# Reordering of the start-up loads, projection and key products, of the first head's leftover row sums, and of the last unit's tail

A Trainium2 kernel in raw Bass, reviewed for correctness before it was run.

## The reference

~~~python
import numpy as np
import jax
import jax.numpy as jnp
def _softmax(x, axis=-1):
    return jax.nn.softmax(x, axis=axis)
def _gelu(x):
    return jax.nn.gelu(x, approximate=True)
def _silu(x):
    return jax.nn.silu(x)
def _sigmoid(x):
    return jax.nn.sigmoid(x)
def _layernorm(x, axis=-1, eps=1e-05):
    m = jnp.mean(x, axis=axis, keepdims=True)
    v = jnp.var(x, axis=axis, keepdims=True)
    return (x - m) / jnp.sqrt(v + eps)
def _scatter_add(tgt, idx, src, axis=0):
    return tgt.at[idx].add(src)
def _segment_sum(src, seg, n):
    return jax.ops.segment_sum(src, seg, n)
kernel_name = 'mk_adj_ffn_d1_adj_r2_6849b8'
def setup_inputs(seed: int=0):
    np.random.seed(seed)
    _w = jnp.asarray
    def _rec_inputs():
        import jax
        import jax.numpy as jnp
        _gk = jax.random.key(seed)
        x = -0.0002928 + 1 * jax.random.normal(jax.random.fold_in(_gk, 1), (8, 1024, 128), jnp.float32)
        _a = jax.random.bernoulli(jax.random.fold_in(_gk, 2), 0.0078125, (1024, 1024))
        _a = jnp.logical_or(_a, jnp.swapaxes(_a, -1, -2))
        _a = jnp.logical_or(_a, jnp.eye(1024, dtype=bool))
        adj = _a.astype(jnp.int32)
        return (x, adj)
    x, adj = _rec_inputs()
    def _L0_gnn_setup():
        import jax, jax.numpy as jnp
        import numpy as np
        ALPHA = 0.2
        key = jax.random.key(seed)
        k1, k2, k3, k4 = jax.random.split(key, 4)
        B, N, Din, Dout = (8, 1024, 128, 128)
        h = jax.random.normal(k1, (B, N, Din), dtype=jnp.float32)
        adj = jax.random.randint(k2, (N, N), 0, 2, dtype=jnp.int32)
        w_bound = float(np.sqrt(6.0 / (Din + Dout)))
        a_bound = float(np.sqrt(6.0 / (2 * Dout + 1)))
        W = jax.random.uniform(k3, (Din, Dout), dtype=jnp.float32, minval=-w_bound, maxval=w_bound)
        a = jax.random.uniform(k4, (2 * Dout, 1), dtype=jnp.float32, minval=-a_bound, maxval=a_bound)
        return {'h': h, 'adj': adj, 'W': W, 'a': a}
    _L0_gnn_all = _L0_gnn_setup()
    _L0_gnn_in = {k: v for k, v in _L0_gnn_all.items() if k in ('W', 'a')}
    del _L0_gnn_all
    def _L0_ffn_setup():
        import jax, jax.numpy as jnp
        import numpy as np
        DIM = 128
        HEADS = 8
        NUM_KEYS = 128
        NUM_KV = NUM_KEYS ** 2
        PK_TOPK = 16
        FINAL_TOPK = 16
        DIM_KEY = DIM // 2
        P = 2
        def _pk(x, Wq_pk, pk_keys):
            b, n, _ = x.shape
            q = (x @ Wq_pk).reshape(b, n, P, HEADS, DIM_KEY).transpose(2, 0, 1, 3, 4)
            sim = jnp.einsum('pbnhd,pkhd->pbnhk', q, pk_keys)
            scores, idx = jax.lax.top_k(sim, PK_TOPK)
            idx0 = idx[0]
            idx1 = idx[1] * NUM_KEYS
            index = (idx0[..., :, None] + idx1[..., None, :]).reshape(b, n, HEADS, PK_TOPK * PK_TOPK)
            score = (scores[0][..., :, None] + scores[1][..., None, :]).reshape(b, n, HEADS, PK_TOPK * PK_TOPK)
            final_scores, pk_idx = jax.lax.top_k(score, FINAL_TOPK)
            final_indices = jnp.take_along_axis(index, pk_idx, axis=-1)
            final_scores = jax.nn.softmax(final_scores, axis=-1)
            return (final_scores, final_indices)
        key = jax.random.key(seed)
        ks = jax.random.split(key, 7)
        b, n = (2, 512)
        std = 0.02
        x = jax.random.normal(ks[0], (b, n, DIM), dtype=jnp.float32)
        Wq_pk = jax.random.normal(ks[1], (DIM, P * HEADS * DIM_KEY), dtype=jnp.float32) * std
        pk_keys = jax.random.normal(ks[2], (P, NUM_KEYS, HEADS, DIM_KEY), dtype=jnp.float32) * std
        Wq = jax.random.normal(ks[3], (DIM, HEADS * DIM), dtype=jnp.float32) * std
        keys_table = jax.random.normal(ks[4], (NUM_KV * HEADS, DIM), dtype=jnp.float32) * std
        values_table = jax.random.normal(ks[5], (NUM_KV * HEADS, DIM), dtype=jnp.float32) * std
        Wo = jax.random.normal(ks[6], (DIM * HEADS, DIM), dtype=jnp.float32) * std
        return {'x': x, 'Wq_pk': Wq_pk, 'pk_keys': pk_keys, 'Wq': Wq, 'keys_table': keys_table, 'values_table': values_table, 'Wo': Wo}
    _L0_ffn_all = _L0_ffn_setup()
    _L0_ffn_in = {k: v for k, v in _L0_ffn_all.items() if k in ('Wq_pk', 'pk_keys', 'Wq', 'keys_table', 'values_table', 'Wo')}
    del _L0_ffn_all
    return {'x': x, 'adj': adj, 'L0_gnn_W': _L0_gnn_in['W'], 'L0_gnn_a': _L0_gnn_in['a'], 'L0_ffn_Wq_pk': _L0_ffn_in['Wq_pk'], 'L0_ffn_pk_keys': _L0_ffn_in['pk_keys'], 'L0_ffn_Wq': _L0_ffn_in['Wq'], 'L0_ffn_keys_table': _L0_ffn_in['keys_table'], 'L0_ffn_values_table': _L0_ffn_in['values_table'], 'L0_ffn_Wo': _L0_ffn_in['Wo']}
def reference(x, adj, L0_gnn_W, L0_gnn_a, L0_ffn_Wq_pk, L0_ffn_pk_keys, L0_ffn_Wq, L0_ffn_keys_table, L0_ffn_values_table, L0_ffn_Wo):
    import jax
    import jax.numpy as jnp
    def _L0_gnn_ref(h, adj, W, a):
        import jax, jax.numpy as jnp
        import numpy as np
        ALPHA = 0.2
        Wh = jnp.matmul(h, W)
        D = W.shape[1]
        e_src = jnp.matmul(Wh, a[:D])
        e_dst = jnp.matmul(Wh, a[D:])
        e = e_src + jnp.swapaxes(e_dst, 1, 2)
        e = jnp.where(e > 0, e, ALPHA * e)
        mask = (adj > 0)[None, :, :]
        e = jnp.where(mask, e, -jnp.inf)
        alpha_w = jax.nn.softmax(e, axis=-1)
        h_prime = jnp.matmul(alpha_w, Wh)
        return jax.nn.elu(h_prime)
    def _L0_ffn_ref(x, Wq_pk, pk_keys, Wq, keys_table, values_table, Wo):
        import jax, jax.numpy as jnp
        import numpy as np
        DIM = 128
        HEADS = 8
        NUM_KEYS = 128
        NUM_KV = NUM_KEYS ** 2
        PK_TOPK = 16
        FINAL_TOPK = 16
        DIM_KEY = DIM // 2
        P = 2
        def _pk(x, Wq_pk, pk_keys):
            b, n, _ = x.shape
            q = (x @ Wq_pk).reshape(b, n, P, HEADS, DIM_KEY).transpose(2, 0, 1, 3, 4)
            sim = jnp.einsum('pbnhd,pkhd->pbnhk', q, pk_keys)
            scores, idx = jax.lax.top_k(sim, PK_TOPK)
            idx0 = idx[0]
            idx1 = idx[1] * NUM_KEYS
            index = (idx0[..., :, None] + idx1[..., None, :]).reshape(b, n, HEADS, PK_TOPK * PK_TOPK)
            score = (scores[0][..., :, None] + scores[1][..., None, :]).reshape(b, n, HEADS, PK_TOPK * PK_TOPK)
            final_scores, pk_idx = jax.lax.top_k(score, FINAL_TOPK)
            final_indices = jnp.take_along_axis(index, pk_idx, axis=-1)
            final_scores = jax.nn.softmax(final_scores, axis=-1)
            return (final_scores, final_indices)
        b, n, d = x.shape
        q = (x @ Wq).reshape(b, n, HEADS, DIM) * DIM ** (-0.5)
        kv_scores, indices = _pk(x, Wq_pk, pk_keys)
        offsets = jnp.arange(HEADS, dtype=indices.dtype) * NUM_KV
        ind = indices + offsets[None, None, :, None]
        k = jnp.einsum('bnhk,bnhkd->bnhd', kv_scores, keys_table[ind])
        v = jnp.einsum('bnhk,bnhkd->bnhd', kv_scores, values_table[ind])
        sim = jnp.einsum('bihd,bjhd->bhij', q, k)
        neg = -jnp.finfo(sim.dtype).max
        causal = jnp.tril(jnp.ones((n, n), dtype=bool))
        sim = jnp.where(causal, sim, neg)
        attn = jax.nn.softmax(sim, axis=-1)
        out = jnp.einsum('bhij,bjhd->bhid', attn, v)
        out = out.transpose(0, 2, 1, 3).reshape(b, n, HEADS * DIM)
        return out @ Wo
    x = x + _L0_gnn_ref(_layernorm(x, axis=-1), adj, L0_gnn_W, L0_gnn_a)
    x = x + _L0_ffn_ref(_layernorm(x, axis=-1), L0_ffn_Wq_pk, L0_ffn_pk_keys, L0_ffn_Wq, L0_ffn_keys_table, L0_ffn_values_table, L0_ffn_Wo)
    return x
_drawn_inputs = setup_inputs
def setup_inputs(seed=0):
    import zlib
    import numpy as np
    out = dict(_drawn_inputs(seed))
    spreads = {}
    factors = {'L0_ffn_Wq_pk': 8.0,
     'L0_ffn_pk_keys': 8.0,
     'L0_ffn_Wq': 64.0,
     'L0_ffn_keys_table': 64.0,
     'L0_ffn_values_table': 8.0,
     'L0_ffn_Wo': 8.0}
    for name, (base, spread) in spreads.items():
        noise = np.random.default_rng([zlib.crc32(name.encode()), seed]).standard_normal(out[name].shape)
        drawn = base * np.exp(spread * noise) if base else spread * noise
        out[name] = jnp.asarray(drawn.astype(out[name].dtype))
    for name, factor in factors.items():
        out[name] = (out[name] * factor).astype(out[name].dtype)
    return out
~~~

## The kernel before

This version passed the check below.

Parts that the change does not touch are left out, as marked.

~~~python
import itertools
from contextlib import ExitStack
import concourse.bass as bass
from concourse import mybir
ALU = mybir.AluOpType
ACT = mybir.ActivationFunctionType
F32 = mybir.dt.float32
BF16 = mybir.dt.bfloat16
I32 = mybir.dt.int32
U32 = mybir.dt.uint32
U8 = mybir.dt.uint8
AX_X = mybir.AxisListType.X
P = 128
BATCH = 8
N = 1024
TILES = N // P
HEADS = 8
DK = 64
TOPK = 16
NUM_KV = P * P
KV = 2 * P
KV_BYTES = 4 * KV
RING = 4
UNITS = TILES
PE_ROWS = 8
EPS = 1e-5
ALPHA = 0.2
EDGE = 256
LEAD = 2
SUMMED = UNITS - LEAD
SETS = (1, 6, 0, 4, 3)
SP_ORDER = (0, 4, 1)
SP_STOP = {0: P, 4: 96, 1: P}
SP_FIRST_ORDER = (2, 0, 4, 1)
NEAR_BEGIN = {1: 2, 4: 4, 5: 3}
NEAR_PARTS = {1: ((2, 0, (20, 16)),), 2: ((2, 36, (20, 16)),), 3: ((2, 72, (20, 16)),),
              4: ((2, 108, (20,)), (4, 96, (16,))),
              5: ((3, 0, (20, 16)),), 6: ((3, 36, (20, 16)),), 7: ((3, 72, (20, 16)),),
              0: ((3, 108, (20,)), (4, 112, (16,)))}
ACT_BEGINS = tuple(NEAR_BEGIN.values())
FIRST_SETS = (3, 4)
FIRST_UNITS = (4, 5, 6, 7)
TURNING = 8
TURNED = 8
SUMMING = 8
FAR_ROW = TOPK - 1
LOADED = 32
BIG = 1e30
TAKEN = -3e38
STAIRS = [(0, 1, 16), (1, 1, 8), (2, 2, 5), (4, 4, 3), (8, 8, 1)]
CAND = sum(i * j for _, i, j in STAIRS)
def gat_and_product_key_attention(nc, x, adj, W, WT, a, WqpkT, keysT, Wq, table, Wo, out):
    with ExitStack() as ctx:
        def sb(name, shape, dt=F32):
            return ctx.enter_context(nc.sbuf_tensor(name, shape, dt))
        def bank(name, shape):
            return ctx.enter_context(nc.psum_tensor(name, shape, F32))
        def sem(name):
            return ctx.enter_context(nc.semaphore(name))
# ... lines 60 to 130 left out
        ps_o = bank("ps_o", [P, 2, P])
        pw_ps = ps_w[:, 0:KV]
        wh_ps = ps_w[:, KV:KV + P + 1]
        ps_sim = ps_v[:, 0, :]
        ps_part = ps_v[:, 1, :]
        oT_ps = ps_o[:, 0, :]
        y_ps = ps_o[:, 1, :]
        w_dma = sem("w_dma")
        in_dma = sem("in_dma")
        adj_dma = sem("adj_dma")
        x_dma = sem("x_dma")
        out_dma = sem("out_dma")
        pe_rows_dma = [sem(f"pe_rows_dma{t}") for t in range(UNITS)]
        dve_rows_dma = [sem(f"dve_rows_dma{t}") for t in range(UNITS)]
        far_row_dma = [sem(f"far_row_dma{t}") for t in SETS]
        far_dma = [sem(f"far_dma{t}") for t in SETS]
        consts = sem("consts")
        dve_step = sem("dve_step")
        a_ready = sem("a_ready")
# ... lines 150 to 205 left out
        def made(t):
            return kv[:, t, :] if t else kv_first[:]
        def gathered(n, t):
            return n * (TOPK - PE_ROWS - (t in SETS)) * 16 + (TOPK - PE_ROWS) * 16
        HALVES = [1 + (t >= 4) for t in range(TILES)]
        HALVES_ALL = sum(HALVES)
        def halves(n, t):
            return n * HALVES_ALL + sum(HALVES[:t])
        wpk_t = ring[0:DK, 0, :, :].rearrange("p a b -> p (a b)")[:, 0:2 * HEADS * P] \
            .rearrange("p (m n) -> p m n", n=P)
        keys_t = ring[0:DK, 1, :, :].rearrange("p a b -> p (a b)")[:, 0:2 * HEADS * P] \
            .rearrange("p (m n) -> p m n", n=P)
        block = ctx.enter_context(nc.Block())
        @block.sync
        def _(sp):
            sp.dma_start(xin[:], x[0].rearrange("(t p) d -> p t d", p=P)).then_inc(x_dma, 16)
            sp.dma_start(w_t[:], WT).then_inc(w_dma, 16)
            sp.dma_start(a_sb[:], a).then_inc(w_dma, 16)
            sp.dma_start(w_ext[:, 0:P], W).then_inc(w_dma, 16)
            sp.dma_start(mask[:].bitcast(I32), adj.rearrange("(t p) n -> p t n", p=P)).then_inc(adj_dma, 16)
            sp.dma_start(wpk_t, WqpkT).then_inc(in_dma, 16)
            sp.dma_start(keys_t, keysT).then_inc(in_dma, 16)
            sp.dma_start(wq[:], Wq.rearrange("p (h n) -> p h n", h=HEADS)).then_inc(in_dma, 16)
            sp.dma_start(wo[:], Wo.rearrange("(h p) n -> p h n", p=P)).then_inc(in_dma, 16)
            def stores(b):
                for t in range(TILES):
                    sp.wait_ge(y_added, b * HEADS * UNITS + (HEADS - 1) * UNITS + t + 1)
                    sp.sem_inc(sp_mark, 1)
                    src = acc[:, bass.ds(b % 2, 1), t * P:(t + 1) * P].rearrange("p o n -> p (o n)")
                    dst_ = out[bass.ds(b, 1), t * P:(t + 1) * P, :].rearrange("o p n -> (o p) n")
                    sp.dma_start(dst_, src).then_inc(out_dma, 16)
            def load(b):
                sp.wait_ge(g_xn, b * TILES)
                sp.sem_inc(sp_mark, 1)
                sp.dma_start(xin[:], x[bass.ds(b, 1)].rearrange("o (t p) d -> (o p) t d", p=P)) \
                    .then_inc(x_dma, 16)
            def far_begin(n, i):
                sp.wait_ge(idx_ready, n * UNITS + SETS[i] + 1)
                sp.sem_inc(sp_mark, 1)
                with nc.allow_non_contiguous_dma(reason="one table address of each token"):
                    sp.dma_start(far_row[0:1, i, :], far_at[:, i:i + 1]).then_inc(far_row_dma[i], 16)
            def far_fetch(n, i, following=None):
                sp.wait_ge(far_row_dma[i], n * 16)
                sp.sem_inc(sp_mark, 1)
                if not (isinstance(n, int) and n == 1):
                    sp.wait_ge(rows_summed, (n - 1) * UNITS + SETS[i] + 1)
                    sp.sem_inc(sp_mark, 1)
                stop = SP_STOP.get(i, P)
# ... lines 254 to 290 left out
            stores(BATCH - 1)
            sp.wait_ge(out_dma, BATCH * TILES * 16)
        @block.gpsimd
        def _(pool):
            nc.gpsimd.memset(ident[:], 0.0).then_inc(consts, 1)
            nc.gpsimd.memset(causal[:], 0.0).then_inc(consts, 1)
            nc.gpsimd.iota(rank_u[:], pattern=[[1, CAND]], base=0, channel_multiplier=0).then_inc(consts, 1)
# ... lines 298 to 302 left out
            nc.gpsimd.affine_select(out=causal[:], in_=causal[:], compare_op=ALU.is_ge, fill=-BIG,
                                    base=0, pattern=[[-1, P]], channel_multiplier=1).then_inc(consts, 1)
            def gathers(t, first=False):
                for k in range(TOPK if first or t not in SETS else FAR_ROW):
                    pool.indirect_dma_start(
                        out=ring[:, t % RING, k, :], out_offset=None, in_=table,
                        in_offset=bass.IndirectOffsetOnAxis(ap=idx[:, t, k:k + 1], axis=0)) \
                        .then_inc(pe_rows_dma[t] if k < PE_ROWS else dve_rows_dma[t], 16)
            for t in range(UNITS):
                pool.wait_ge(idx_ready, t + 1)
                if t == 0:
                    pool.wait_ge(pk_mm, 4)
                if t >= RING:
                    pool.wait_ge(rows_summed, t - RING + 1)
                gathers(t, True)
            with pool.Fori(1, BATCH * HEADS) as n:
                for t in range(UNITS):
                    pool.wait_ge(idx_ready, n * UNITS + t + 1)
                    pool.wait_ge(rows_summed, n * UNITS + t - RING + 1)
                    pool.sem_inc(pool_mark, 1)
                    gathers(t)
        @block.scalar
        def _(act):
            def projection(bn):
                act.wait_ge(hvar, bn + 1)
                nc.scalar.activation(rstd[:], mv[:, :, 1], ACT.Sqrt).then_inc(hstd, 1)
                for c in range(2):
                    act.wait_ge(hn_tp, 2 * bn + c + 1)
                    nc.scalar.copy(hnT[:, c * 512:(c + 1) * 512], ps_p[:, c, :]).then_inc(hnT_copied, 1)
                for t in range(TILES):
                    act.wait_ge(wh_mm, TILES * bn + t + 1)
                    nc.scalar.copy(wh[:, t, :], ps_p[:, t % 2, 0:P + 1]).then_inc(wh_copied, 1)
                for c in range(2):
                    act.wait_ge(dst_mm, 2 * bn + c + 1)
                    nc.scalar.copy(dst[:, c * 512:(c + 1) * 512], ps_p[:, c, :]).then_inc(dst_copied, 1)
            def graph_exp(g):
                act.wait_ge(g_edge, (g + 1) * (1 + N // EDGE))
                nc.scalar.activation(hn[:], edge[:], ACT.Exp, bias=row[:, R_NM:R_NM + 1],
                                     accum_out=row[:, R_SUM:R_SUM + 1]).then_inc(g_exp, 1)
            def graph_copy(g):
                for c in range(2):
                    act.wait_ge(g_tp, 2 * g + c + 1)
                    nc.scalar.copy(hnT[:, c * 512:(c + 1) * 512], ps_p[:, c, :]).then_inc(g_tp_copied, 1)
            def graph_elu(g):
                act.wait_ge(g_neg, g + 1)
                nc.scalar.activation(hneg[:], hneg[:], ACT.Exp).then_inc(g_elu, 1)
            def graph_sqrt(g):
                act.wait_ge(g_var, g + 1)
                nc.scalar.activation(row[:, R_STD:R_STD + 1], row[:, R_STD:R_STD + 1], ACT.Sqrt).then_inc(g_std, 1)
            def graph_keep(bn, it, g):
                act.wait_ge(g_xnT, g + 1)
                act.sem_inc(act_mark, 1)
                nc.scalar.copy(xnT[:, bass.ds(bn % 2, 1), bass.ds(it * P, P)].rearrange("p o n -> p (o n)"),
                               ps_t[:, 1, :]).then_inc(g_xnT_copied, 1)
            def choose_begin(b, a_unit, t):
                if not isinstance(a_unit, int) or a_unit >= 2:
                    act.wait_ge(q_mm, a_unit - 1)
                act.wait_ge(g_xnT_copied, b * TILES + t + 1)
                act.sem_inc(act_mark, 1)
                nc.scalar.copy(xt[:, t % 2, :],
                               xnT[:, bass.ds(b % 2, 1), t * P:(t + 1) * P].rearrange("p o n -> p (o n)")) \
                    .then_inc(xt_copied, 1)
            def choose_query(a_unit, t):
                act.wait_ge(q_mm, a_unit + 1)
                nc.scalar.mul(qT[:, t * P:(t + 1) * P], ps_t[:, 2, :], float(P) ** -0.5).then_inc(q_copied, 1)
            def choose_softmax(a_unit):
                act.wait_ge(top_ready, a_unit + 1)
                nc.scalar.activation(ew[:], top[:], ACT.Exp, bias=ntop[:, 0:1],
                                     accum_out=ewsum[:, 0:1]).then_inc(exp_top, 1)
            def query_weights(h, heads_done):
                act.wait_ge(q_mm, heads_done * UNITS)
                act.sem_inc(act_mark, 1)
                nc.scalar.copy(wq_cur[:], wq[:, bass.ds(h, 1), :].rearrange("p o n -> p (o n)")) \
                    .then_inc(wq_copied, 1)
            def diagonals(n, t):
                act.wait_ge(pw_mm, n * UNITS + t)
                act.wait_ge(wgt_ready, n * UNITS + t + 1)
                for k in range(PE_ROWS):
                    nc.scalar.mul(diag[:, k, :], ident[:], wgt[:, t, k:k + 1]).then_inc(diag_ready, 1)
            def attend_begin(n, t):
                act.wait_ge(k_tp, n * UNITS + t + 1)
                nc.scalar.copy(kT[:, t * P:(t + 1) * P], ps_t[:, 0, :]).then_inc(k_copied, 1)
            def attend_exp(n, t):
                cols = (t + 1) * P
                act.wait_ge(max_ready, n * UNITS + t + 1)
                nc.scalar.activation(prob[:, 0:cols], ps_s[:, 0:cols], ACT.Exp, bias=nmax[:, 0:1],
                                     accum_out=psum_row[:, 0:1]).then_inc(p_exp, 1)
            def attend_turned(n, t):
                cols = (t + 1) * P
                for c in range(HALVES[t]):
                    m = min(512, cols - 512 * c)
                    act.wait_ge(p_tp, halves(n, t) + c + 1)
                    nc.scalar.copy(probT[:, c * 512:c * 512 + m], ps_p[:, c, 0:m]).then_inc(p_copied, 1)
            def attend_out(n, t):
                act.wait_ge(o_mm, n * UNITS + t + 1)
                nc.scalar.copy(oT[:], oT_ps).then_inc(o_copied, 1)
            def keep_first():
                nc.scalar.copy(kv[:, 0, P:KV], kv_first[:, P:KV]).then_inc(first_kept, 1)
            def near_begin(n, i):
                act.wait_ge(idx_ready, n * UNITS + SETS[i] + 1)
                act.sem_inc(act_mark, 1)
                with nc.allow_non_contiguous_dma(reason="one table address of each token"):
                    act.dma_start(far_row[0:1, i, :], far_at[:, i:i + 1]).then_inc(far_row_dma[i], 16)
            def near_fetch(n, t, first):
                for i, start, loads in NEAR_PARTS[t]:
                    if first and (t not in FIRST_UNITS or i not in FIRST_SETS):
# ... lines 409 to 411 left out
                    if not (isinstance(n, int) and n == 1):
                        act.wait_ge(rows_summed, (n - 1) * UNITS + SETS[i] + 1)
                        act.sem_inc(act_mark, 1)
                    for rows in loads:
# ... lines 416 to 420 left out
                            yield act.dma_start(far[start + j:start + j + 1, i, :].bitcast(U8),
                                                table_bytes[bass.ds(at[j], KV_BYTES)]).then_inc(far_dma[i], 16)
                        start += rows
            def some(fetch, rows):
                for _ in itertools.islice(fetch, rows):
                    pass
            act.wait_ge(aux_mm, 1)
            nc.scalar.copy(w_ext[:, P:P + 1], wh_ps[:, 0:1]).then_inc(aux_copied, 1)
            nc.scalar.copy(w_dst[:], wh_ps[:, 1:P + 1]).then_inc(aux_copied, 1)
            projection(0)
            for g in range(4):
                act.wait_ge(pk_mm, g + 1)
                nc.scalar.copy(pk[:].rearrange("p h s n -> p (h s n)")[:, g * 512:(g + 1) * 512],
                               ps_s[:, g % 2 * 512:(g % 2 + 1) * 512]).then_inc(pk_copied, 1)
            act.wait_ge(in_dma, 4 * 16)
            nc.scalar.copy(wq_cur[:], wq[:, 0, :]).then_inc(wq_copied, 1)
            graph_exp(0)
            graph_copy(0)
            for it in range(TILES):
                if it >= LEAD:
                    diagonals(0, it - LEAD)
                graph_elu(it)
                graph_sqrt(it)
                graph_keep(0, it, it)
                choose_begin(0, it, it)
                choose_query(it, it)
                if it < TILES - 1:
# ... lines 448 to 453 left out
            def head(b, h, n, graph, ahead, first=False):
                if ahead and not first:
                    query_weights((h + 1) % HEADS, n + 1)
                for t in range(UNITS):
# ... lines 458 to 473 left out
                        t1 = (t + 1) % UNITS
                        n1 = n + 1 + (t + 1) // UNITS
                        choose_begin(n1 // HEADS if graph else BATCH - 1, n1 * UNITS + t1, t1)
                    some(fetch, TURNING)
                    if t or not first:
                        attend_turned(*behind)
                    some(fetch, TURNED)
                    if ahead:
                        choose_softmax((n + 1) * UNITS + t)
                    attend_begin(n, t)
                    if t < UNITS - 1:
                        if not first or t + 1 > SUMMED:
                            diagonals(n, t + 1)
                    elif ahead:
                        diagonals(n + 1, 0)
                    some(fetch, SUMMING)
                    if t or not first:
                        attend_out(*behind)
                    if t == 0:
                        keep_first()
                    if ahead:
                        choose_query((n + 1) * UNITS + t, t)
                    if graph and t == 1:
                        graph_exp(g)
                    if graph and t == 2:
                        graph_copy(g)
# ... lines 500 to 517 left out
        def _(pe):
            def projection(bn):
                if not isinstance(bn, int):
                    pe.wait_ge(p_copied, halves((bn - 1) * HEADS, 0) - HALVES[-1])
                elif bn:
                    pe.wait_ge(g_tp_copied, 2 * TILES)
                for c in range(2):
                    pe.wait_ge(hn_ready, TILES * bn + 4 * c + 4)
                    for j in range(4):
                        t = 4 * c + j
                        ins = nc.tensor.transpose(ps_p[:, c, j * P:(j + 1) * P], hn[:, t * P:(t + 1) * P], ident[:])
                    ins.then_inc(hn_tp, 1)
                pe.wait_ge(hnT_copied, 2 * bn + 2)
                if isinstance(bn, int) and bn == 0:
                    pe.wait_ge(aux_copied, 2)
                for t in range(TILES):
                    if t >= 2:
                        pe.wait_ge(wh_copied, TILES * bn + t - 1)
                    nc.tensor.matmul(ps_p[:, t % 2, 0:P + 1], hnT[:, t * P:(t + 1) * P], w_ext[:],
                                     start=True, stop=True).then_inc(wh_mm, 1)
                pe.wait_ge(wh_copied, TILES * (bn + 1))
                for c in range(2):
                    nc.tensor.matmul(ps_p[:, c, :], w_dst[:], hnT[:, c * 512:(c + 1) * 512],
                                     start=True, stop=True).then_inc(dst_mm, 1)
            def graph_transposes(g):
                pe.wait_ge(g_exp, g + 1)
                for c in range(2):
                    for j in range(4):
                        t = 4 * c + j
                        ins = nc.tensor.transpose(ps_p[:, c, j * P:(j + 1) * P], hn[:, t * P:(t + 1) * P], ident[:])
                    ins.then_inc(g_tp, 1)
            def graph_sum(bn, g, place):
                pe.wait_ge(wh_copied, TILES * (bn + 1))
                pe.wait_ge(g_neg, g)
                pe.wait_ge(g_tp_copied, 2 * g + 2)
                for j in range(TILES):
                    ins = nc.tensor.matmul(place[:, 0:P], hnT[:, j * P:(j + 1) * P], wh[:, j, 0:P],
                                           start=(j == 0), stop=(j == TILES - 1))
                ins.then_inc(g_mm, 1)
            def graph_turn(g, queries):
                pe.wait_ge(g_xn, g + 1)
                pe.wait_ge(g_xnT_copied, g)
                pe.wait_ge(q_copied, queries)
                nc.tensor.transpose(ps_t[:, 1, :], xn[:], ident[:]).then_inc(g_xnT, 1)
            def similarities(h, a_unit, t):
                pe.wait_ge(xt_copied, a_unit + 1)
                pe.wait_ge(sim_read, a_unit)
                if isinstance(a_unit, int) and a_unit == 0:
                    pe.wait_ge(pk_copied, 4)
                nc.tensor.matmul(ps_sim, xt[:, t % 2, :],
                                 pk[:, bass.ds(h, 1), :, :].rearrange("p o s n -> p (o s n)"),
                                 start=True, stop=True).then_inc(sim_mm, 1)
            def query(a_unit, t):
                pe.wait_ge(q_copied, a_unit)
                pe.wait_ge(wq_copied, heads_made[0])
                nc.tensor.matmul(ps_t[:, 2, :], wq_cur[:], xt[:, t % 2, :], start=True, stop=True) \
                    .then_inc(q_mm, 1)
            heads_made = [1]
            def weigh(n, t, graph):
                u = n * UNITS + t
                pe.wait_ge(pe_rows_dma[t], (n + 1) * PE_ROWS * 16)
                pe.wait_ge(diag_ready, (u + 1) * PE_ROWS)
                pe.wait_ge(rows_summed, u)
                if t == 4 and graph:
                    pe.wait_ge(g_neg, n + TILES + 1)
                for k in range(PE_ROWS):
                    ins = nc.tensor.matmul(pw_ps, diag[:, k, :], ring[:, t % RING, k, :],
                                           start=(k == 0), stop=(k == PE_ROWS - 1))
                ins.then_inc(pw_mm, 1)
            def turn_keys(n, t):
                u = n * UNITS + t
                pe.wait_ge(rows_summed, u + 1)
                pe.wait_ge(q_copied, min((n + 1) * UNITS + t, BATCH * HEADS * UNITS) if isinstance(n, int)
                           else (n + 1) * UNITS + t)
                if t == 6:
                    pe.wait_ge(g_xnT_copied, graph_rows[0])
                nc.tensor.transpose(ps_t[:, 0, :], made(t)[:, 0:P], ident[:]).then_inc(k_tp, 1)
            def scores(n, t):
                u = n * UNITS + t
                if isinstance(n, int) and u == 0:
                    pe.wait_ge(g_neg, TILES)
                pe.wait_ge(k_copied, u + 1)
                pe.wait_ge(p_exp, u)
                q = qT[:, t * P:(t + 1) * P]
                cols = (t + 1) * P
                for c in range(HALVES[t]):
                    m = min(512, cols - 512 * c)
                    nc.tensor.matmul(ps_s[:, c * 512:c * 512 + m], q, kT[:, c * 512:c * 512 + m],
                                     start=True, stop=(c < HALVES[t] - 1))
                nc.tensor.matmul(ps_s[:, t * P:cols], ident[:], causal[:], start=False, stop=True) \
                    .then_inc(s_mm, 1)
            batch_made = [1]
            def attend_turn(n, t, graph):
                u = n * UNITS + t
                first_unit = isinstance(u, int) and u == 0
                pe.wait_ge(p_exp, u + 1)
                pe.wait_ge(p_copied, halves(n, t))
                if t == 2 and graph:
                    pe.wait_ge(g_tp_copied, graph_rows[0] * 2)
                if t == UNITS - 1 or first_unit:
                    pe.wait_ge(dst_copied, batch_made[0] * 2)
                for c in range(HALVES[t]):
                    for j in range(4 * c, min(4 * c + 4, t + 1)):
                        ins = nc.tensor.transpose(ps_p[:, c, (j % 4) * P:(j % 4 + 1) * P],
                                                  prob[:, j * P:(j + 1) * P], ident[:])
                    ins.then_inc(p_tp, 1)
            def attend_sum(n, t):
                u = n * UNITS + t
                pe.wait_ge(y_added, u)
                pe.wait_ge(p_copied, halves(n, t) + HALVES[t])
                if t == 1:
                    pe.wait_ge(first_kept, n + 1)
                for j in range(t + 1):
                    values = kv[:, j, P:KV] if t else kv_first[:, P:KV]
                    ins = nc.tensor.matmul(oT_ps, values, probT[:, j * P:(j + 1) * P],
                                           start=(j == 0), stop=(j == t))
                ins.then_inc(o_mm, 1)
            def attend_out(h, n, t):
                pe.wait_ge(o_copied, n * UNITS + t + 1)
                nc.tensor.matmul(y_ps, oT[:], wo[:, bass.ds(h, 1), :].rearrange("p o n -> p (o n)"),
                                 start=True, stop=True).then_inc(y_mm, 1)
            graph_rows = [None]
            pe.wait_ge(w_dma, 3 * 16)
            pe.wait_ge(a_ready, 2)
            nc.tensor.matmul(wh_ps, w_t[:], a_ext[:], start=True, stop=True).then_inc(aux_mm, 1)
            pe.wait_ge(consts, 5 + HEADS)
            projection(0)
            pe.wait_ge(in_dma, 4 * 16)
            for g in range(4):
                if g >= 2:
                    pe.wait_ge(pk_copied, g - 1)
                for j in range(4):
                    m = 4 * g + j
                    ins = nc.tensor.matmul(ps_s[:, (4 * (g % 2) + j) * P:(4 * (g % 2) + j + 1) * P],
                                           wpk_t[:, m, :], keys_t[:, m, :], start=True, stop=True)
                ins.then_inc(pk_mm, 1)
            pe.wait_ge(dst_copied, 2)
            graph_transposes(0)
            graph_sum(0, 0, ps_s)
            for it in range(TILES):
                graph_turn(it, it)
                similarities(0, it, it)
                query(it, it)
                if it >= LEAD:
                    weigh(0, it - LEAD, False)
                if it < TILES - 1:
                    graph_transposes(it + 1)
                    graph_sum(0, it + 1, ps_s)
            pe.wait_ge(rows_summed, SUMMED)
            similarities(1, UNITS, 0)
            def head(b, h, n, graph, ahead, first=False):
                heads_made[0] = n + 2
                batch_made[0] = b + 2 if graph else BATCH
                graph_rows[0] = n + TILES + 1 if graph else BATCH * TILES
                for t in range(UNITS):
                    behind = (n, t - 1) if t else (n - 1, UNITS - 1)
                    if not first or t >= SUMMED:
                        weigh(n, t, graph)
                    if graph and t == 6:
                        graph_turn(n + TILES, (n + 1) * UNITS + t)
                    if t or not first:
                        attend_turn(*behind, graph)
                    turn_keys(n, t)
                    if graph and t == 3:
                        graph_sum(b + 1, n + TILES, wh_ps)
                    if ahead:
                        t1 = (t + 1) % UNITS
                        n1 = n + 1 + (t + 1) // UNITS
                        similarities(n1 % HEADS, n1 * UNITS + t1, t1)
                    if t or not first:
                        attend_sum(*behind)
                    scores(n, t)
                    if ahead:
                        query((n + 1) * UNITS + t, t)
                    if graph and t == 2:
                        pe.wait_ge(p_copied, halves(n, 2))
                        graph_transposes(n + TILES)
                    if t:
# ... lines 696 to 715 left out
        def _(dve):
            steps = [0]
            def step(ins):
                steps[0] += 1
                ins.then_inc(dve_step, 1)
                return steps[0]
            def after(count):
                dve.wait_ge(dve_step, count)
            def clear_steps():
                after(steps[0])
                dve.sem_clear(dve_step)
                steps[0] = 0
            def projection(bn):
                dve.wait_ge(x_dma, 16 * (bn + 1))
                for t in range(TILES):
                    c = step(nc.vector.bn_stats(stat[:, t, :], xin[:, t, :]))
# ... lines 732 to 734 left out
                after(c)
                nc.vector.tensor_scalar(mv[:, :, 1], mv[:, :, 1], EPS, None, ALU.add).then_inc(hvar, 1)
                dve.wait_ge(hstd, bn + 1)
                c = step(nc.vector.reciprocal(rstd[:], rstd[:]))
                after(c)
                dve.wait_ge(g_mm, TILES * bn)
                for t in range(TILES):
                    nc.vector.tensor_scalar(hn[:, t * P:(t + 1) * P], xin[:, t, :], mv[:, t, 0:1],
                                            rstd[:, t:t + 1], ALU.subtract, ALU.mult).then_inc(hn_ready, 1)
            def graph_edges(bn, it, g):
                src = wh[:, bass.ds(it, 1), P:P + 1].rearrange("p o n -> p (o n)")
# ... lines 746 to 822 left out
            def choose_sets(h, t, a_unit):
# ... lines 824 to 844 left out
                return c
            def choose_sums(n, t, a_unit, c, add):
                add(n, t, PE_ROWS)
                add(n, t, PE_ROWS + 1)
                dve.wait_ge(sim_read, a_unit + 1)
                after(c)
                at = 0
# ... lines 852 to 868 left out
                after(c)
                nc.vector.tensor_scalar(ntop[:], top[:, 0:1], -1.0, None, ALU.mult).then_inc(top_ready, 1)
                c = step(nc.vector.max_index(pos[:, 8:16], top[:, 8:16], cleft[:]))
                add(n, t, PE_ROWS + 6)
# ... lines 873 to 875 left out
                return c
            def choose_rows(t, a_unit, c):
                after(c)
                for k in range(TOPK):
# ... lines 880 to 884 left out
                    i = SETS.index(t)
                    step(nc.vector.tensor_scalar(far_at[:, i:i + 1], idxf[:, FAR_ROW:FAR_ROW + 1], float(KV_BYTES), None,
                                                 ALU.mult))
                nc.vector.tensor_copy(idx[:, t, :], idxf[:]).then_inc(idx_ready, 1)
            def weights(t, a_unit):
                dve.wait_ge(exp_top, a_unit + 1)
                c = step(nc.vector.reciprocal(ewsum[:, 1:2], ewsum[:, 0:1]))
                after(c)
                nc.vector.tensor_scalar(wgt[:, t, :], ew[:], ewsum[:, 1:2], None, ALU.mult).then_inc(wgt_ready, 1)
            dve.wait_ge(consts, 5 + HEADS)
            step(nc.vector.tensor_copy(rank[:], rank_u[:]))
            step(nc.vector.memset(row[:], 0.0))
            dve.wait_ge(w_dma, 3 * 16)
            nc.vector.tensor_copy(a_ext[:, 0:1], a_sb[:, 0:1]).then_inc(a_ready, 1)
            nc.vector.tensor_copy(a_ext[:, 1:P + 1], a_sb[:, 1:2].broadcast_to([P, P])).then_inc(a_ready, 1)
            projection(0)
            dve.wait_ge(adj_dma, 16)
            for t in range(TILES):
                c = step(nc.vector.tensor_scalar(mask[:, t, :], mask[:, t, :].bitcast(I32), 0, -BIG,
                                                 ALU.is_le, ALU.mult))
            after(c)
            graph_edges(0, 0, 0)
            for it in range(TILES):
                graph_elu(it, it, ps_s)
                graph_out(0, it, it, True)
                graph_norm(it)
                if it < TILES - 1:
                    graph_edges(0, it + 1, it + 1)
                c = choose_sets(0, it, it)
                if it >= LEAD:
                    dve.wait_ge(dve_rows_dma[it - LEAD], (TOPK - PE_ROWS) * 16)
                    c = choose_sums(0, it - LEAD, it, c, add_row)
                    sum_rows(0, it - LEAD)
                else:
                    c = choose_sums(0, it, it, c, no_row)
                choose_rows(it, it, c)
                weights(it, it)
            clear_steps()
            def row_max(n, t):
                dve.wait_ge(s_mm, n * UNITS + t + 1)
                nc.vector.tensor_reduce(nmax[:], ps_s[:, 0:(t + 1) * P], AX_X, ALU.max, negate=True) \
                    .then_inc(max_ready, 1)
            def add_head(b, n, t):
                u = n * UNITS + t
                dve.wait_ge(p_exp, u + 1)
                c = step(nc.vector.reciprocal(rz[:], psum_row[:]))
                after(c)
                dve.wait_ge(y_mm, u + 1)
                place = acc[:, bass.ds(b % 2, 1), t * P:(t + 1) * P].rearrange("p o n -> p (o n)")
                nc.vector.scalar_tensor_tensor(out=place, in0=y_ps, scalar=rz[:, 0:1], in1=place,
                                               op0=ALU.mult, op1=ALU.add).then_inc(y_added, 1)
            def head(b, h, n, graph, ahead, first=False):
                for t in range(UNITS):
# ... lines 938 to 943 left out
                        weights(t - 1, a_unit - 1)
                    if t >= 2:
                        add_head(b, n, t - 2)
                    elif not first:
                        add_head((n - 1) // HEADS, n - 1, UNITS - 2 + t)
                    if t:
                        row_max(n, t - 1)
                    elif not first:
                        row_max(n - 1, UNITS - 1)
                    dve.wait_ge(dve_rows_dma[t], gathered(n, t))
                    if first and t < SUMMED:
                        c = choose_sums(n, t, a_unit, c, no_row)
                        choose_rows(t, a_unit, c)
                    elif ahead:
                        c = choose_sums(n, t, a_unit, c, add_row)
                        sum_rows(n, t)
                        choose_rows(t, a_unit, c)
                    else:
                        dve.wait_ge(sim_mm, BATCH * HEADS * UNITS + 1)
                        for k in range(PE_ROWS, TOPK):
                            add_row(n, t, k)
                        sum_rows(n, t)
                    if graph:
                        g = n + TILES
                        if t == 0:
# ... lines 969 to 993 left out
def kernel(x, adj, L0_gnn_W, L0_gnn_a, L0_ffn_Wq_pk, L0_ffn_pk_keys, L0_ffn_Wq, L0_ffn_keys_table,
# ... lines 995 to 999 left out
    W = f(L0_gnn_W)
# ... lines 1001 to 1010 left out
    for name, v in ins.items():
        v = np.ascontiguousarray(v)
        arrays[f"in_{name}"] = v
        args.append(nc.dram_tensor(f"in_{name}", v.shape, mybir.dt.from_np(v.dtype), kind="ExternalInput").ap())
    args.append(nc.dram_tensor("out_x", (BATCH, N, P), F32, kind="ExternalOutput").ap())
# ... lines 1016 to 1018 left out
~~~

## The change

The change shortens the kernel's start and end. Adjacency arrives in two loads and is masked tile by tile. The first projection computes its destination scores in `ps_s` after one `wh` tile, and the key products are split around the first graph row. In the first head, the two units the prologue leaves unsummed (6 and 7) are summed at trips 1 and 2, so their ring slots come free for the next gathers. In the last head, the final unit finishes its predecessor's attention before its own weighing and starts half of its scores early, and `attend_sum` starts once the first half of the turned probabilities is copied.

~~~diff
--- before.py
+++ after.py
@@ -27,8 +27,10 @@
 ALPHA = 0.2
 EDGE = 256
 LEAD = 2
 SUMMED = UNITS - LEAD
+SOON = 2
+LATE = {1: SUMMED, 2: SUMMED + 1}
 SETS = (1, 6, 0, 4, 3)
 SP_ORDER = (0, 4, 1)
 SP_STOP = {0: P, 4: 96, 1: P}
 SP_FIRST_ORDER = (2, 0, 4, 1)
@@ -136,8 +138,10 @@
         oT_ps = ps_o[:, 0, :]
         y_ps = ps_o[:, 1, :]
         w_dma = sem("w_dma")
         in_dma = sem("in_dma")
+        wq_dma = sem("wq_dma")
+        adj_rest_dma = sem("adj_rest_dma")
         adj_dma = sem("adj_dma")
         x_dma = sem("x_dma")
         out_dma = sem("out_dma")
         pe_rows_dma = [sem(f"pe_rows_dma{t}") for t in range(UNITS)]
@@ -214,20 +218,25 @@
         wpk_t = ring[0:DK, 0, :, :].rearrange("p a b -> p (a b)")[:, 0:2 * HEADS * P] \
             .rearrange("p (m n) -> p m n", n=P)
         keys_t = ring[0:DK, 1, :, :].rearrange("p a b -> p (a b)")[:, 0:2 * HEADS * P] \
             .rearrange("p (m n) -> p m n", n=P)
+        def products(g):
+            return ps_s[:, g * 512:(g + 1) * 512] if g < 2 else ps_p[:, g - 2, :]
         block = ctx.enter_context(nc.Block())
         @block.sync
         def _(sp):
             sp.dma_start(xin[:], x[0].rearrange("(t p) d -> p t d", p=P)).then_inc(x_dma, 16)
             sp.dma_start(w_t[:], WT).then_inc(w_dma, 16)
             sp.dma_start(a_sb[:], a).then_inc(w_dma, 16)
             sp.dma_start(w_ext[:, 0:P], W).then_inc(w_dma, 16)
-            sp.dma_start(mask[:].bitcast(I32), adj.rearrange("(t p) n -> p t n", p=P)).then_inc(adj_dma, 16)
+            sp.dma_start(mask[:, 0:SOON, :].bitcast(I32), adj[0:SOON * P, :].rearrange("(t p) n -> p t n", p=P)) \
+                .then_inc(adj_dma, 16)
             sp.dma_start(wpk_t, WqpkT).then_inc(in_dma, 16)
             sp.dma_start(keys_t, keysT).then_inc(in_dma, 16)
-            sp.dma_start(wq[:], Wq.rearrange("p (h n) -> p h n", h=HEADS)).then_inc(in_dma, 16)
-            sp.dma_start(wo[:], Wo.rearrange("(h p) n -> p h n", p=P)).then_inc(in_dma, 16)
+            sp.dma_start(mask[:, SOON:TILES, :].bitcast(I32),
+                         adj[SOON * P:N, :].rearrange("(t p) n -> p t n", p=P)).then_inc(adj_rest_dma, 16)
+            sp.dma_start(wq[:], Wq.rearrange("p (h n) -> p h n", h=HEADS)).then_inc(wq_dma, 16)
+            sp.dma_start(wo[:], Wo.rearrange("(h p) n -> p h n", p=P)).then_inc(wq_dma, 16)
             def stores(b):
                 for t in range(TILES):
                     sp.wait_ge(y_added, b * HEADS * UNITS + (HEADS - 1) * UNITS + t + 1)
                     sp.sem_inc(sp_mark, 1)
@@ -334,8 +343,29 @@
                     nc.scalar.copy(wh[:, t, :], ps_p[:, t % 2, 0:P + 1]).then_inc(wh_copied, 1)
                 for c in range(2):
                     act.wait_ge(dst_mm, 2 * bn + c + 1)
                     nc.scalar.copy(dst[:, c * 512:(c + 1) * 512], ps_p[:, c, :]).then_inc(dst_copied, 1)
+            def first_projection():
+                act.wait_ge(hvar, 1)
+                nc.scalar.activation(rstd[:], mv[:, :, 1], ACT.Sqrt).then_inc(hstd, 1)
+                nc.scalar.activation(psum_row[:], mv[:, 0, 0:1], ACT.Exp)
+                for c in range(2):
+                    act.wait_ge(hn_tp, c + 1)
+                    nc.scalar.copy(hnT[:, c * 512:(c + 1) * 512], ps_p[:, c, :]).then_inc(hnT_copied, 1)
+                act.wait_ge(wh_mm, 1)
+                nc.scalar.copy(wh[:, 0, :], ps_p[:, 0, 0:P + 1]).then_inc(wh_copied, 1)
+                for c in range(2):
+                    act.wait_ge(dst_mm, c + 1)
+                    nc.scalar.copy(dst[:, c * 512:(c + 1) * 512], ps_s[:, c * 512:(c + 1) * 512]) \
+                        .then_inc(dst_copied, 1)
+                for t in range(1, TILES):
+                    act.wait_ge(wh_mm, t + 1)
+                    nc.scalar.copy(wh[:, t, :], ps_p[:, t % 2, 0:P + 1]).then_inc(wh_copied, 1)
+            def products_copy(groups):
+                for g in groups:
+                    act.wait_ge(pk_mm, g + 1)
+                    nc.scalar.copy(pk[:].rearrange("p h s n -> p (h s n)")[:, g * 512:(g + 1) * 512], products(g)) \
+                        .then_inc(pk_copied, 1)
             def graph_exp(g):
                 act.wait_ge(g_edge, (g + 1) * (1 + N // EDGE))
                 nc.scalar.activation(hn[:], edge[:], ACT.Exp, bias=row[:, R_NM:R_NM + 1],
                                      accum_out=row[:, R_SUM:R_SUM + 1]).then_inc(g_exp, 1)
@@ -426,17 +456,15 @@
                     pass
             act.wait_ge(aux_mm, 1)
             nc.scalar.copy(w_ext[:, P:P + 1], wh_ps[:, 0:1]).then_inc(aux_copied, 1)
             nc.scalar.copy(w_dst[:], wh_ps[:, 1:P + 1]).then_inc(aux_copied, 1)
-            projection(0)
-            for g in range(4):
-                act.wait_ge(pk_mm, g + 1)
-                nc.scalar.copy(pk[:].rearrange("p h s n -> p (h s n)")[:, g * 512:(g + 1) * 512],
-                               ps_s[:, g % 2 * 512:(g % 2 + 1) * 512]).then_inc(pk_copied, 1)
-            act.wait_ge(in_dma, 4 * 16)
+            first_projection()
+            graph_exp(0)
+            products_copy(range(0, 2))
+            graph_copy(0)
+            products_copy(range(2, 4))
+            act.wait_ge(wq_dma, 2 * 16)
             nc.scalar.copy(wq_cur[:], wq[:, 0, :]).then_inc(wq_copied, 1)
-            graph_exp(0)
-            graph_copy(0)
             for it in range(TILES):
                 if it >= LEAD:
                     diagonals(0, it - LEAD)
                 graph_elu(it)
@@ -479,16 +507,21 @@
                         attend_turned(*behind)
                     some(fetch, TURNED)
                     if ahead:
                         choose_softmax((n + 1) * UNITS + t)
+                    ends = t == UNITS - 1 and not ahead
+                    if ends:
+                        attend_out(*behind)
                     attend_begin(n, t)
                     if t < UNITS - 1:
-                        if not first or t + 1 > SUMMED:
+                        if not first:
                             diagonals(n, t + 1)
+                        elif t == 1:
+                            diagonals(n, SUMMED + 1)
                     elif ahead:
                         diagonals(n + 1, 0)
                     some(fetch, SUMMING)
-                    if t or not first:
+                    if (t or not first) and not ends:
                         attend_out(*behind)
                     if t == 0:
                         keep_first()
                     if ahead:
@@ -527,10 +560,8 @@
                         t = 4 * c + j
                         ins = nc.tensor.transpose(ps_p[:, c, j * P:(j + 1) * P], hn[:, t * P:(t + 1) * P], ident[:])
                     ins.then_inc(hn_tp, 1)
                 pe.wait_ge(hnT_copied, 2 * bn + 2)
-                if isinstance(bn, int) and bn == 0:
-                    pe.wait_ge(aux_copied, 2)
                 for t in range(TILES):
                     if t >= 2:
                         pe.wait_ge(wh_copied, TILES * bn + t - 1)
                     nc.tensor.matmul(ps_p[:, t % 2, 0:P + 1], hnT[:, t * P:(t + 1) * P], w_ext[:],
@@ -538,8 +569,33 @@
                 pe.wait_ge(wh_copied, TILES * (bn + 1))
                 for c in range(2):
                     nc.tensor.matmul(ps_p[:, c, :], w_dst[:], hnT[:, c * 512:(c + 1) * 512],
                                      start=True, stop=True).then_inc(dst_mm, 1)
+            def first_projection():
+                for c in range(2):
+                    pe.wait_ge(hn_ready, 4 * c + 4)
+                    for j in range(4):
+                        t = 4 * c + j
+                        ins = nc.tensor.transpose(ps_p[:, c, j * P:(j + 1) * P], hn[:, t * P:(t + 1) * P], ident[:])
+                    ins.then_inc(hn_tp, 1)
+                pe.wait_ge(hnT_copied, 2)
+                pe.wait_ge(aux_copied, 2)
+                for t in range(TILES):
+                    if t >= 2:
+                        pe.wait_ge(wh_copied, t - 1)
+                    nc.tensor.matmul(ps_p[:, t % 2, 0:P + 1], hnT[:, t * P:(t + 1) * P], w_ext[:],
+                                     start=True, stop=True).then_inc(wh_mm, 1)
+                    if t == 0:
+                        for c in range(2):
+                            nc.tensor.matmul(ps_s[:, c * 512:(c + 1) * 512], w_dst[:], hnT[:, c * 512:(c + 1) * 512],
+                                             start=True, stop=True).then_inc(dst_mm, 1)
+            def key_products(groups):
+                for g in groups:
+                    for j in range(4):
+                        m = 4 * g + j
+                        ins = nc.tensor.matmul(products(g)[:, j * P:(j + 1) * P],
+                                               wpk_t[:, m, :], keys_t[:, m, :], start=True, stop=True)
+                    ins.then_inc(pk_mm, 1)
             def graph_transposes(g):
                 pe.wait_ge(g_exp, g + 1)
                 for c in range(2):
                     for j in range(4):
@@ -591,17 +647,21 @@
                            else (n + 1) * UNITS + t)
                 if t == 6:
                     pe.wait_ge(g_xnT_copied, graph_rows[0])
                 nc.tensor.transpose(ps_t[:, 0, :], made(t)[:, 0:P], ident[:]).then_inc(k_tp, 1)
-            def scores(n, t):
+            def scores_begin(n, t):
+                pe.wait_ge(k_copied, n * UNITS + t)
+                pe.wait_ge(p_exp, n * UNITS + t)
+                nc.tensor.matmul(ps_s[:, 0:512], qT[:, t * P:(t + 1) * P], kT[:, 0:512], start=True, stop=True)
+            def scores(n, t, begun=0):
                 u = n * UNITS + t
                 if isinstance(n, int) and u == 0:
                     pe.wait_ge(g_neg, TILES)
                 pe.wait_ge(k_copied, u + 1)
                 pe.wait_ge(p_exp, u)
                 q = qT[:, t * P:(t + 1) * P]
                 cols = (t + 1) * P
-                for c in range(HALVES[t]):
+                for c in range(begun, HALVES[t]):
                     m = min(512, cols - 512 * c)
                     nc.tensor.matmul(ps_s[:, c * 512:c * 512 + m], q, kT[:, c * 512:c * 512 + m],
                                      start=True, stop=(c < HALVES[t] - 1))
                 nc.tensor.matmul(ps_s[:, t * P:cols], ident[:], causal[:], start=False, stop=True) \
@@ -623,12 +683,14 @@
                     ins.then_inc(p_tp, 1)
             def attend_sum(n, t):
                 u = n * UNITS + t
                 pe.wait_ge(y_added, u)
-                pe.wait_ge(p_copied, halves(n, t) + HALVES[t])
+                pe.wait_ge(p_copied, halves(n, t) + 1)
                 if t == 1:
                     pe.wait_ge(first_kept, n + 1)
                 for j in range(t + 1):
+                    if j == 4:
+                        pe.wait_ge(p_copied, halves(n, t) + 2)
                     values = kv[:, j, P:KV] if t else kv_first[:, P:KV]
                     ins = nc.tensor.matmul(oT_ps, values, probT[:, j * P:(j + 1) * P],
                                            start=(j == 0), stop=(j == t))
                 ins.then_inc(o_mm, 1)
@@ -640,21 +702,17 @@
             pe.wait_ge(w_dma, 3 * 16)
             pe.wait_ge(a_ready, 2)
             nc.tensor.matmul(wh_ps, w_t[:], a_ext[:], start=True, stop=True).then_inc(aux_mm, 1)
             pe.wait_ge(consts, 5 + HEADS)
-            projection(0)
-            pe.wait_ge(in_dma, 4 * 16)
-            for g in range(4):
-                if g >= 2:
-                    pe.wait_ge(pk_copied, g - 1)
-                for j in range(4):
-                    m = 4 * g + j
-                    ins = nc.tensor.matmul(ps_s[:, (4 * (g % 2) + j) * P:(4 * (g % 2) + j + 1) * P],
-                                           wpk_t[:, m, :], keys_t[:, m, :], start=True, stop=True)
-                ins.then_inc(pk_mm, 1)
+            first_projection()
+            pe.wait_ge(in_dma, 2 * 16)
             pe.wait_ge(dst_copied, 2)
+            key_products(range(0, 2))
+            pe.wait_ge(wh_copied, TILES)
             graph_transposes(0)
+            pe.wait_ge(pk_copied, 1)
             graph_sum(0, 0, ps_s)
+            key_products(range(2, 4))
             for it in range(TILES):
                 graph_turn(it, it)
                 similarities(0, it, it)
                 query(it, it)
@@ -670,17 +728,30 @@
                 batch_made[0] = b + 2 if graph else BATCH
                 graph_rows[0] = n + TILES + 1 if graph else BATCH * TILES
                 for t in range(UNITS):
                     behind = (n, t - 1) if t else (n - 1, UNITS - 1)
-                    if not first or t >= SUMMED:
+                    if t == UNITS - 1 and not ahead:
+                        attend_turn(*behind, graph)
+                        attend_sum(*behind)
+                        attend_out(h, *behind)
                         weigh(n, t, graph)
+                        scores_begin(n, t)
+                        turn_keys(n, t)
+                        scores(n, t, 1)
+                        break
+                    if not first:
+                        weigh(n, t, graph)
+                    elif t in LATE:
+                        weigh(n, LATE[t], graph)
                     if graph and t == 6:
                         graph_turn(n + TILES, (n + 1) * UNITS + t)
                     if t or not first:
                         attend_turn(*behind, graph)
                     turn_keys(n, t)
                     if graph and t == 3:
                         graph_sum(b + 1, n + TILES, wh_ps)
+                    if first and t in LATE:
+                        pe.wait_ge(rows_summed, LATE[t] + 1)
                     if ahead:
                         t1 = (t + 1) % UNITS
                         n1 = n + 1 + (t + 1) // UNITS
                         similarities(n1 % HEADS, n1 * UNITS + t1, t1)
@@ -890,21 +961,22 @@
                 dve.wait_ge(exp_top, a_unit + 1)
                 c = step(nc.vector.reciprocal(ewsum[:, 1:2], ewsum[:, 0:1]))
                 after(c)
                 nc.vector.tensor_scalar(wgt[:, t, :], ew[:], ewsum[:, 1:2], None, ALU.mult).then_inc(wgt_ready, 1)
+            def neighbours(t):
+                return step(nc.vector.tensor_scalar(mask[:, t, :], mask[:, t, :].bitcast(I32), 0, -BIG,
+                                                    ALU.is_le, ALU.mult))
             dve.wait_ge(consts, 5 + HEADS)
             step(nc.vector.tensor_copy(rank[:], rank_u[:]))
             step(nc.vector.memset(row[:], 0.0))
             dve.wait_ge(w_dma, 3 * 16)
             nc.vector.tensor_copy(a_ext[:, 0:1], a_sb[:, 0:1]).then_inc(a_ready, 1)
             nc.vector.tensor_copy(a_ext[:, 1:P + 1], a_sb[:, 1:2].broadcast_to([P, P])).then_inc(a_ready, 1)
             projection(0)
             dve.wait_ge(adj_dma, 16)
-            for t in range(TILES):
-                c = step(nc.vector.tensor_scalar(mask[:, t, :], mask[:, t, :].bitcast(I32), 0, -BIG,
-                                                 ALU.is_le, ALU.mult))
-            after(c)
+            after(neighbours(0))
             graph_edges(0, 0, 0)
+            neighbours(1)
             for it in range(TILES):
                 graph_elu(it, it, ps_s)
                 graph_out(0, it, it, True)
                 graph_norm(it)
@@ -918,8 +990,11 @@
                 else:
                     c = choose_sums(0, it, it, c, no_row)
                 choose_rows(it, it, c)
                 weights(it, it)
+                if it + SOON < TILES:
+                    dve.wait_ge(adj_rest_dma, 16)
+                    neighbours(it + SOON)
             clear_steps()
             def row_max(n, t):
                 dve.wait_ge(s_mm, n * UNITS + t + 1)
                 nc.vector.tensor_reduce(nmax[:], ps_s[:, 0:(t + 1) * P], AX_X, ALU.max, negate=True) \
@@ -949,15 +1024,17 @@
                     if t:
                         row_max(n, t - 1)
                     elif not first:
                         row_max(n - 1, UNITS - 1)
-                    dve.wait_ge(dve_rows_dma[t], gathered(n, t))
-                    if first and t < SUMMED:
+                    u = LATE.get(t) if first else t
+                    if u is not None:
+                        dve.wait_ge(dve_rows_dma[u], gathered(n, u))
+                    if first and u is None:
                         c = choose_sums(n, t, a_unit, c, no_row)
                         choose_rows(t, a_unit, c)
                     elif ahead:
-                        c = choose_sums(n, t, a_unit, c, add_row)
-                        sum_rows(n, t)
+                        c = choose_sums(n, u, a_unit, c, add_row)
+                        sum_rows(n, u)
                         choose_rows(t, a_unit, c)
                     else:
                         dve.wait_ge(sim_mm, BATCH * HEADS * UNITS + 1)
                         for k in range(PE_ROWS, TOPK):
~~~

## The check

The check is the build for the chip, then a run in the instruction-level simulator with its race detector on. The run must end, and the outputs must be finite and agree with the reference within bounds. The ways it can end:

A. it passes
B. a data race: two accesses to the same memory (SBUF, PSUM or DRAM) that nothing orders, a PSUM bank conflict among them
C. a semaphore race: a wait that different increments can meet, or an increment or clear that is not ordered with a wait and can change what the wait sees
D. deadlock or hang: instructions wait on each other for ever, whether the build finds the cycle, the simulator stops, or the run times out
E. NaN or inf turns up in an output or on the way
F. wrong values: finite, but they differ from the reference by more than the check allows
G. a read of memory that was never written or still holds another tile's data, or an access out of bounds
H. the build refuses the kernel: no space, an operand or instruction that the hardware rules do not allow, or a check of the builder such as low-precision accumulation
I. the chip stops the program with an error

## The review, before the run

**Load semaphores.** `in_dma` now counts two loads and PE waits for `2 * 16`. `wq_dma` counts two and ACT waits for `2 * 16`. `wo` reaches PE through ACT's `wq_copied`, which `query` awaits before any `attend_out`. `adj_dma` covers mask tiles 0 and 1. `adj_rest_dma` is awaited before `neighbours(it + SOON)`, which covers tiles 2 to 7. `neighbours(1)` and later tiles get no immediate `after`. Each is issued most of a trip before `graph_edges` reads its tile, and any wait on a newer step count covers it.

**First projection.** The `wh` tiles alternate the two `ps_p` banks. Tile t waits `wh_copied, t - 1`, so the copy of tile t-2 is done. The destination product goes to the unused `ps_s`. ACT copies `wh[0]`, then `dst`, then `wh[1..7]`, so `dst_copied` 2 no longer implies every `wh` tile. `graph_edges(0,0,0)` needs only tile 0. Later edges follow `g_mm` 1, and `graph_sum` waits `wh_copied` 8. This is safe.

**Key products.** Groups 0 and 1 write `ps_s` after `dst_copied` 2. `graph_transposes(0)` writes `ps_p` after `wh_copied` 8. `graph_sum` reuses `ps_s` bank 0 after `pk_copied` 1. Groups 2 and 3 write `ps_p` after `graph_sum` has waited `g_tp_copied` 2. The next transposes follow `similarities(0,0,0)`, which waits `pk_copied` 4. ACT's order (exp, copies 0–1, graph copy, copies 2–3) matches PE's order, so there is no cycle. Pool still waits `pk_mm` 4 before overwriting the ring.

**The unsignalled Exp.** It reads `mv` after `hvar` and writes `psum_row`. `mv` is written and `psum_row` touched again only much later, behind subsequent in-order ACT increments. `exp(mean)` is finite.

**First head, units 6 and 7.**
- PE trip 1 runs `weigh(0,6)`, needing `diag_ready` 56, `rows_summed` 6 and `pe_rows_dma[6]` 128.
- ACT trip 1 runs `diagonals(0,7)` after `pw_mm` 7 and `wgt_ready` 8. PE trip 2 uses it at `diag_ready` 64.
- `diagonals(0,6)` is in an omitted part. The old guard `t + 1 > SUMMED` skipped it inside the loop, so it should precede the head.
- DVE overwrites `wgt[:, 6]` at trip 7 and `wgt[:, 7]` in the next head, both after their uses.
- `ps_part` shares a bank with `ps_sim`. DVE trip 1 adds only after `sim_mm` 10, and PE's next `similarities` waits `rows_summed` 7. Trip 2 uses 11 and 8.
- `wh_ps` shares a bank with `pw_ps`. The trip-2 wait for `rows_summed` 8 precedes `graph_sum` at trip 3. The next `weigh` follows `graph_turn`'s `g_xn` wait.
- Gathers (1,2) and (1,3) wait `rows_summed` 7 and 8, so the ring slots are free.
- DVE dropped the `dve_rows_dma[t]` wait on trips without a late unit. Units 0–5 were awaited in the prologue, and 6 and 7 are awaited at trips 1 and 2, before `idx` is rewritten.

**`attend_sum`.** It waits `halves + 1`, then `halves + 2` at `j == 4`. `HALVES` is 2 exactly for t ≥ 4, so both `probT` halves are covered.

**Last unit.** PE runs turn, sum and out for (63,6) before `weigh`. ACT moves `attend_out` ahead of `attend_begin` to match. DVE's `add_head(63,5)` gives `y_added` 510 and its `row_max(63,6)` leads to `p_exp` 511, both before it needs `pw_mm` 512. `scores_begin` waits `k_copied` 511 and `p_exp` 511, and `qT` was covered by earlier `turn_keys` waits. `scores(n, t, 1)` then writes the second half and the causal term. The `break` skips the ordinary `attend_out`, which was already issued.

**Least trust.** The first-head schedule deserves the least, because it moves two units across two shared PSUM banks and leans on the omitted `diagonals(0,6)`. The numbers close on every visible line.

A 84%, B 5%, C 1%, D 4%, E 1%, F 2%, G 1%, H 2%, I 0%.

Forecast: A

## The result

The version passed the check. It also gave the right result on a Trainium2 chip.

## Why

The check passed and the chip gave the right result. The orderings below are read from the printed code. The counter-cases are worked on paper and were not run.

**Late row sums and the `ps_v` bank.** `ps_sim` and `ps_part` are two views of `ps_v`. At trip 1 of the first head DVE sums unit 6, and at trip 2 unit 7. In other heads PE's next `similarities` is kept off DVE's row sums by `turn_keys`, which waits `rows_summed` for the same unit.

Here `turn_keys(0,1)` asks only for `rows_summed` 2, which the prologue already passed. The new line `pe.wait_ge(rows_summed, LATE[t] + 1)` asks for 7 and then 8. `sim_read` does not replace it, because `choose_sums` waits for that after two of the unit's adds and makes further adds later. Without the line, PE could write `ps_sim` while DVE still works in the same bank.

That wait does not lock. PE runs `weigh(n, LATE[t], graph)` earlier in the same trip, so the `pw_mm` that DVE needs comes first. Its diagonals for unit 7 are made by ACT at trip 1, before PE's trip 2 needs `diag_ready` 64. Those for unit 6 lie in omitted lines.

**The `ps_w` bank.** `pw_ps` and `wh_ps` share it. `graph_sum(b + 1, n + TILES, wh_ps)` runs at trip 3, after the trip-2 wait for `rows_summed` 8, so the last `pw_ps` result has been used.

**Gather counts.** In the first head DVE now waits `dve_rows_dma[u]` only at the two late trips. For n = 0, `gathered` is 128 for every unit. The prologue awaited that value for units 0 to 5, and trips 1 and 2 await it for units 6 and 7.

**Last unit.** On PE, `attend_out(h, *behind)` waits `o_copied` 511 and stands before `turn_keys(n, t)`, which raises `k_tp` to 512. On ACT, the `if ends:` line puts `attend_out(*behind)` before `attend_begin(n, t)`, which waits `k_tp` 512.

Had only PE's order changed, ACT would stand at `k_tp` 512 with its `oT` copy still ahead. PE would stand at `o_copied` 511 with its transpose still ahead. Neither could move.

`scores_begin` overwrites `ps_s` columns 0 to 511. Its wait for `p_exp` 511 means the previous exponential has read them, and `k_copied` 511 means `kT` tiles 0 to 6 exist. `qT` is safe because `turn_keys(63,6)` waited `q_copied` 512, the clamped total. `scores(n, t, 1)` then does the second half and the causal term.

**Start-up banks.**
- `dst` passes through `ps_s`, and `key_products(range(0, 2))` overwrites it only after `pe.wait_ge(dst_copied, 2)`.
- That wait no longer implies all `wh` copies, so `pe.wait_ge(wh_copied, TILES)` guards `ps_p` before `graph_transposes(0)`.
- `graph_sum` reuses the first bank of `ps_s` after `pk_copied` 1.
- Groups 2 and 3 land in `ps_p` after `graph_sum` has waited `g_tp_copied` 2. `similarities` for unit 0 waits `pk_copied` 4 before the next transposes.
- ACT's order matches: exponential, copies 0 and 1, graph copy, copies 2 and 3.

**`attend_sum`.** The first wait covers tiles 0 to 3, and `if j == 4` adds the second. `HALVES` is 2 exactly where j reaches 4.

**Not settled.** The bodies of `add_row` and `sum_rows`, all but the first line of `graph_edges`, and the declarations of `ps_v` and `ps_w` are omitted. That `ps_v` and `ps_w` are one bank each, how `ps_part` is used inside a unit, and which wait covers `neighbours(1)` and later tiles before they are read, are therefore inferred. No run removes any single wait, so the need for each rests on reading.

## On a chip

The Trainium skill's page "VectorE: DVE Perf Modes" reports stale same-engine reads on trn2 when no semaphore separates two consecutive operations. Here `neighbours` for tiles 1 to 7 is issued with no `after` of its own and appears to lean on later waits; the right result on a Trainium2 chip supports that arrangement, but the number of chip runs is not shown.

## The review in hindsight

The forecast of A was right. The deciding step was "PE's next `similarities` waits `rows_summed` 7. Trip 2 uses 11 and 8", which found the wait that replaces the cover `turn_keys` gives in other heads. For the tail, "ACT moves `attend_out` ahead of `attend_begin` to match" named the line that avoids a deadlock, though the review did not work out the cycle with 511 and 512.

Two steps were asserted more firmly than the visible lines allow. "Later edges follow `g_mm` 1" and "any wait on a newer step count covers it" both depend on omitted bodies: the second holds only if such a wait stands before the read. Both are consistent with the pass. The review's "most of a trip before" is also too long a distance: only `graph_elu`, `graph_out` and `graph_norm` stand between `neighbours` and the `graph_edges` that reads its tile.

## What to carry to other kernels

When work moves to another trip, look for waits that used to protect a shared PSUM bank only because their unit number matched the trip, and check that an explicit wait with the new number stands in their place. When one engine's order is changed so that it waits for a peer earlier, check whether the peer's matching step must move too, and write both orders side by side with their counts. When a producer's copies are reordered, recheck what a final count such as `dst_copied` 2 still implies.
